# Expert-row gather and combine on GpSimd in the attention phase: a four-tile buffer, earlier route loads and a new order of gathers and combines

A Trainium2 kernel in raw Bass, reviewed for correctness before it was run.

## The reference

~~~python
import numpy as np
import jax
import jax.numpy as jnp
def _softmax(x, axis=-1):
    return jax.nn.softmax(x, axis=axis)
def _gelu(x):
    return jax.nn.gelu(x, approximate=True)
def _silu(x):
    return jax.nn.silu(x)
def _sigmoid(x):
    return jax.nn.sigmoid(x)
def _layernorm(x, axis=-1, eps=1e-05):
    m = jnp.mean(x, axis=axis, keepdims=True)
    v = jnp.var(x, axis=axis, keepdims=True)
    return (x - m) / jnp.sqrt(v + eps)
def _scatter_add(tgt, idx, src, axis=0):
    return tgt.at[idx].add(src)
def _segment_sum(src, seg, n):
    return jax.ops.segment_sum(src, seg, n)
kernel_name = 'mk_prb_d1_jaxref_r4_4a2708'
def setup_inputs(seed: int=0):
    np.random.seed(seed)
    _w = jnp.asarray
    def _L0_attn_setup():
        import jax, jax.numpy as jnp
        import numpy as np
        B, S, D_MODEL, H, D = (2, 512, 256, 16, 64)
        SCALE = 1.0 / float(np.sqrt(D))
        def _rope(t, c, s):
            d2 = t.shape[-1] // 2
            t1, t2 = (t[..., :d2], t[..., d2:])
            return jnp.concatenate([t1 * c - t2 * s, t1 * s + t2 * c], axis=-1)
        key = jax.random.key(seed)
        ks = jax.random.split(key, 5)
        x = jax.random.normal(ks[0], (B, S, D_MODEL), jnp.float32)
        qkv_w = jax.random.normal(ks[1], (3 * H * D, D_MODEL), jnp.float32) * 0.02
        out_w = jax.random.normal(ks[2], (D_MODEL, H * D), jnp.float32) * 0.02
        bias_p = jax.random.uniform(ks[3], (H, 1, 1), jnp.float32) * 2.0
        bias_a = jax.random.uniform(ks[4], (H, 1, 1), jnp.float32)
        rope_freqs = 10000.0 ** (-jnp.arange(D // 2, dtype=jnp.float32) / (D // 2))
        return {'x': x, 'qkv_w': qkv_w, 'out_w': out_w, 'bias_p': bias_p, 'bias_a': bias_a, 'rope_freqs': rope_freqs}
    _L0_attn_in = _L0_attn_setup()
    def _L0_ffn_setup():
        import jax, jax.numpy as jnp
        import numpy as np
        key = jax.random.key(seed)
        k1, k2, k3, k4 = jax.random.split(key, 4)
        B, T, M = (4, 512, 256)
        E, F = (16, 1024)
        x = jax.random.normal(k1, (B, T, M), dtype=jnp.float32) * 0.02
        Wg = jax.random.normal(k2, (M, E), dtype=jnp.float32) * 0.02
        w1 = jax.random.normal(k3, (E, M, F), dtype=jnp.float32) * 0.02
        w2 = jax.random.normal(k4, (E, F, M), dtype=jnp.float32) * 0.02
        return {'x': x, 'Wg': Wg, 'w1': w1, 'w2': w2}
    _L0_ffn_in = _L0_ffn_setup()
    _d = {'L0_attn_x': _L0_attn_in['x'], 'L0_attn_qkv_w': _L0_attn_in['qkv_w'], 'L0_attn_out_w': _L0_attn_in['out_w'], 'L0_attn_bias_p': _L0_attn_in['bias_p'], 'L0_attn_bias_a': _L0_attn_in['bias_a'], 'L0_attn_rope_freqs': _L0_attn_in['rope_freqs'], 'L0_ffn_Wg': _L0_ffn_in['Wg'], 'L0_ffn_w1': _L0_ffn_in['w1'], 'L0_ffn_w2': _L0_ffn_in['w2']}
    _x0 = _d['L0_attn_x']
    _d['L0_attn_x'] = jax.random.normal(jax.random.fold_in(jax.random.key(seed), 1), (8, 512, 256), dtype=_x0.dtype)
    del _x0
    return _d
def reference(L0_attn_x, L0_attn_qkv_w, L0_attn_out_w, L0_attn_bias_p, L0_attn_bias_a, L0_attn_rope_freqs, L0_ffn_Wg, L0_ffn_w1, L0_ffn_w2):
    def _L0_attn_ref(x, qkv_w, out_w, bias_p, bias_a, rope_freqs):
        import jax, jax.numpy as jnp
        import numpy as np
        B, S, D_MODEL, H, D = (2, 512, 256, 16, 64)
        SCALE = 1.0 / float(np.sqrt(D))
        def _rope(t, c, s):
            d2 = t.shape[-1] // 2
            t1, t2 = (t[..., :d2], t[..., d2:])
            return jnp.concatenate([t1 * c - t2 * s, t1 * s + t2 * c], axis=-1)
        Bb, Ss, _ = x.shape
        qkv = (x @ qkv_w.T).reshape(Bb, Ss, 3, H, D)
        q = qkv[:, :, 0].transpose(0, 2, 1, 3)
        k = qkv[:, :, 1].transpose(0, 2, 1, 3)
        v = qkv[:, :, 2].transpose(0, 2, 1, 3)
        pos = jnp.arange(Ss, dtype=jnp.float32)
        ang = pos[:, None] * rope_freqs[None, :]
        c = jnp.cos(ang)[None, None]
        s = jnp.sin(ang)[None, None]
        q = _rope(q, c, s)
        k = _rope(k, c, s)
        scores = jnp.einsum('bhqd,bhkd->bhqk', q, k) * SCALE
        p = jnp.maximum(bias_p, 0.01)
        a = jnp.maximum(bias_a, 0.01)
        dist = jnp.abs(pos[None, :] - pos[:, None])
        kb = -p * jnp.log1p(a * dist)
        attn = jax.nn.softmax(scores + kb[None], axis=-1)
        out = jnp.einsum('bhqk,bhkd->bhqd', attn, v)
        out = out.transpose(0, 2, 1, 3).reshape(Bb, Ss, H * D)
        return out @ out_w.T
    def _L0_ffn_ref(x, Wg, w1, w2):
        import jax, jax.numpy as jnp
        import numpy as np
        d = x.shape[-1]
        xr = x.reshape(-1, d)
        S = xr.shape[0]
        E = Wg.shape[1]
        C = (S + E - 1) // E
        gate = jax.nn.softmax(xr @ Wg, axis=-1)
        idx = jnp.argmax(gate, axis=1)
        gates_s = jnp.take_along_axis(gate, idx[:, None], axis=1)[:, 0]
        onehot = jax.nn.one_hot(idx, E, dtype=jnp.int32)
        loc = jnp.sum((jnp.cumsum(onehot, axis=0) - 1) * onehot, axis=1)
        valid = loc < C
        loc_pad = jnp.minimum(loc, C)
        dispatched = jnp.zeros((E, C + 1, d), dtype=x.dtype).at[idx, loc_pad].set(xr)
        dispatched = dispatched[:, :C]
        h = jax.nn.relu(jnp.einsum('ecm,emf->ecf', dispatched, w1))
        expert_out = jnp.einsum('ecf,efm->ecm', h, w2)
        gathered = expert_out[idx, jnp.minimum(loc, C - 1)]
        combined = gathered * (gates_s * valid.astype(x.dtype))[:, None]
        return combined.reshape(x.shape)
    x = L0_attn_x
    xn = _layernorm(x, axis=-1)
    x = x + _L0_attn_ref(xn, L0_attn_qkv_w, L0_attn_out_w, L0_attn_bias_p, L0_attn_bias_a, L0_attn_rope_freqs) + _L0_ffn_ref(xn, L0_ffn_Wg, L0_ffn_w1, L0_ffn_w2)
    return x
_drawn_inputs = setup_inputs
def setup_inputs(seed=0):
    import zlib
    import numpy as np
    out = dict(_drawn_inputs(seed))
    spreads = {}
    factors = {'L0_attn_rope_freqs': 64.0,
     'L0_ffn_Wg': 3.836,
     'L0_ffn_w1': 4.492,
     'L0_ffn_w2': 3.725,
     'L0_attn_bias_p': 2.733,
     'L0_attn_bias_a': 3.211}
    for name, (base, spread) in spreads.items():
        noise = np.random.default_rng([zlib.crc32(name.encode()), seed]).standard_normal(out[name].shape)
        drawn = base * np.exp(spread * noise) if base else spread * noise
        out[name] = jnp.asarray(drawn.astype(out[name].dtype))
    for name, factor in factors.items():
        out[name] = (out[name] * factor).astype(out[name].dtype)
    return out
~~~

## The kernel before

This version passed the check below.

Parts that the change does not touch are left out, as marked.

~~~python
import math
from contextlib import ExitStack
import concourse.bass as bass
from concourse import mybir
F32 = mybir.dt.float32
F16 = mybir.dt.float16
I32 = mybir.dt.int32
U32 = mybir.dt.uint32
ALU = mybir.AluOpType
ACT = mybir.ActivationFunctionType
AX_X = mybir.AxisListType.X
P = 128
BANK = 512
NB, S, M = 8, 512, 256
H, D = 16, 64
E, F, C = 16, 1024, 256
TOK = NB * S
NT = TOK // P
TPB = S // P
KT = M // P
NG, HG = 4, 4
SW = S + (TPB - 1) * P
EPS = 1e-5
TWO_PI_PARTS = (6.28125, 0.0019340515136718750, 1.2554228305816650e-06, 3.8192e-10)
INV_TWO_PI = 0.15915494309189535
PI_BELOW = 3.1415925
ROUND = 12582912.0
P_SCALE = 16384.0
LOG_P_SCALE = math.log(P_SCALE)
PAIRS = NG * HG * TPB // 2
EARLY_SCATTERS = 24
FILLS = 6
# ... lines 33 to 48 left out
def layer(nc, x, qkv_w, out_w, bias_p, bias_a, rope_freqs, wg, w1, w2, out):
    x_tiles = x.rearrange("b (t p) m -> p (b t) m", p=P)
    xt_dram = nc.dram_tensor("xt_dram", (NB, P, 2 * KT * S), F16, kind="Internal").ap()
    slots_dram = nc.dram_tensor("slots_dram", (E * C, M), F32, kind="Internal").ap()
    expert_dram = nc.dram_tensor("expert_dram", (E * C, M), F32, kind="Internal").ap()
    source_dram = nc.dram_tensor("source_dram", (NB, P, TPB), U32, kind="Internal").ap()
    gate_dram = nc.dram_tensor("gate_dram", (NB, P, TPB), F32, kind="Internal").ap()
    with ExitStack() as whole:
        def keep(name, shape, dt=F32):
            return whole.enter_context(nc.sbuf_tensor(name, shape, dt))
        def sem(name):
            return whole.enter_context(nc.semaphore(name))
# ... lines 61 to 73 left out
        with ExitStack() as early:
            raw = early.enter_context(nc.sbuf_tensor("raw", [P, 2, 2, 2048], F32))
            xa = early.enter_context(nc.sbuf_tensor("xa", [P, NT, M], F32))
            scatter_to = early.enter_context(nc.sbuf_tensor("scatter_to", [P, NT], U32))
# ... lines 78 to 96 left out
def prepare(nc, sem, x_tiles, qkv_w, out_w, bias_p, bias_a, rope_freqs, wg, w1, w2, xt_dram, slots_dram,
            source_dram, gate_dram, ident, wt, wot, trig, scale, inverse, score_scale, y_scale, coef,
            slope, strips, raw, xa, scatter_to, scattered, ld_we):
    GROUPS = 4
    GT = NT // GROUPS
    nsin, cos, sin = (trig[:, i, :] for i in range(3))
    with ExitStack() as ctx:
        def sb(name, shape, dt=F32):
            return ctx.enter_context(nc.sbuf_tensor(name, shape, dt))
# ... lines 106 to 135 left out
        psx = [ctx.enter_context(nc.psum_tensor(f"psx{i}", [P, KT, S], F32)) for i in range(2)]
        psw = [ctx.enter_context(nc.psum_tensor(f"psw{i}", [P, BANK], F32)) for i in range(2)]
        psg = ctx.enter_context(nc.psum_tensor("psg", [P, BANK], F32))
        psn = ctx.enter_context(nc.psum_tensor("psn", [P, BANK], F32))
# ... lines 140 to 156 left out
        NW = 3 * H * D // P * KT // 4
        NWO = H * D // P // 2
# ... lines 159 to 165 left out
        def _(sp):
            for b in range(NB):
                sp.dma_start(xa[:, b * TPB:(b + 1) * TPB, :], x_tiles[:, b * TPB:(b + 1) * TPB, :]).then_inc(ld_x[b], 16)
                if b == 0:
                    for q in range(4):
                        sp.dma_start(freq[32 * q:32 * q + 32, :], rope_freqs.unsqueeze(1)).then_inc(ld_small, 16)
                    sp.dma_start(wg_sb[:], wg.rearrange("(k p) e -> p k e", p=P)).then_inc(ld_small, 16)
                    sp.dma_start(slope[:], bias_a.rearrange("h a b -> (a b) h").to_broadcast([P, H])).then_inc(ld_small, 16)
                    sp.dma_start(raw_p[:], bias_p.rearrange("h a b -> (a b) h").to_broadcast([P, H])).then_inc(ld_small, 16)
            for b in range(NB):
                sp.wait_ge(xt_lo, b + 1)
# ... lines 177 to 182 left out
                elif b < 6:
                    rows = slots_dram[(b - 2) * 1024:(b - 1) * 1024, :].rearrange("(p r) m -> p r m", p=P)
                    sp.dma_start(rows, zeros[:].unsqueeze(1).to_broadcast([P, 8, M])).then_inc(slots_zeroed, 16)
            sp.wait_ge(routed, 1)
            sp.dma_start(source_dram.rearrange("b p t -> p b t"), gather_from[:].rearrange("p (b t) -> p b t", b=NB)).then_inc(routes_stored, 16)
            sp.dma_start(gate_dram.rearrange("b p t -> p b t"), gate[:].rearrange("p (b t) -> p b t", b=NB)).then_inc(routes_stored, 16)
            sp.wait_ge(w_ps, NW + NWO)
            for r in range(2):
# ... lines 191 to 196 left out
        @block.gpsimd
        def _(pool):
            nc.gpsimd.memset(zeros[:], 0.0).then_inc(zero_ready, 1)
            nc.gpsimd.memset(ones[:], 1.0).then_inc(pool_chain, 1)
            nc.gpsimd.memset(onesh[:], 1.0).then_inc(pool_chain, 1)
            nc.gpsimd.memset(ident[:], 0.0).then_inc(pool_chain, 1)
            pool.wait_ge(pool_chain, 3)
            nc.gpsimd.affine_select(out=ident[:], in_=ident[:], compare_op=ALU.not_equal, fill=1.0, base=0,
                                    pattern=[[-1, P]], channel_multiplier=1).then_inc(const_ready, 1)
            nc.gpsimd.affine_select(out=before[:], in_=onesh[:], compare_op=ALU.is_gt, fill=0.0, base=0,
                                    pattern=[[1, P]], channel_multiplier=-1).then_inc(const_ready, 1)
            nc.gpsimd.iota(pos[:], pattern=[[1, S]], base=0, channel_multiplier=0).then_inc(const_ready, 1)
            nc.gpsimd.iota(iota_e[:], pattern=[[0, NT], [1, E]], base=0, channel_multiplier=0).then_inc(const_ready, 1)
            nc.gpsimd.iota(strips[:, 0, :].bitcast(I32), pattern=[[1, SW]], base=-(SW - S),
                           channel_multiplier=-1).then_inc(dist_ready, 1)
            for g in range(GROUPS):
                pool.wait_ge(rstd_ready, g + 1)
                for t in range(g * GT + GT - 2, g * GT + GT):
                    nc.gpsimd.tensor_scalar(xa[:, t, :], xa[:, t, :], moments[:, t, 0:1], sd[:, 1, t:t + 1],
                                            ALU.subtract, ALU.mult).then_inc(xn_pool, 1)
            pool.wait_ge(slots_zeroed, 64)
            pool.wait_ge(routed, 1)
            pool.wait_ge(xn_ready, NT - 2 * GROUPS)
            pool.wait_ge(xn_pool, 2 * GROUPS)
            for t in range(EARLY_SCATTERS):
                scatter(nc, slots_dram, scatter_to, xa, t).then_inc(scattered, 16)
# ... lines 223 to 270 left out
        def _(dve):
# ... lines 272 to 369 left out
            link(nc.vector.tensor_scalar(col[:, 6, :], col[:, 6, :], -1.0, 1.0, ALU.mult, ALU.add))
            nc.vector.tensor_tensor(gate[:], col[:, 6, :], col[:, 2, :], ALU.mult).then_inc(routed, 1)
            dve.wait_ge(sin_ready, 3)
            link(nc.vector.tensor_tensor(cos, cos, cos, ALU.mult))
# ... lines 374 to 386 left out
        def _(pe):
# ... lines 388 to 397 left out
            for b in range(NB):
                if b >= 2:
                    pe.wait_ge(xt_lo, b - 1)
                g = b * TPB // GT
                pe.wait_ge(xn_ready, g * (GT - 2) + (TPB if b % 2 == 0 else GT - 2))
                if b % 2:
                    pe.wait_ge(xn_pool, 2 * g + 2)
# ... lines 405 to 447 left out
def experts(nc, sem, w1, w2, slots_dram, expert_dram, ident, raw, xa, scatter_to, scattered, ld_w, xt_dram, xcur, x_loaded):
    FT = F // P
    CT = C // P
    SCALING = 10
    with ExitStack() as ctx:
        def sb(name, shape, dt=F32):
            return ctx.enter_context(nc.sbuf_tensor(name, shape, dt))
# ... lines 455 to 471 left out
        psd = ctx.enter_context(nc.psum_tensor("psd", [P, KT, C], F32))
        psh = [ctx.enter_context(nc.psum_tensor(f"psh{i}", [P, BANK], F32)) for i in range(4)]
        pso = [ctx.enter_context(nc.psum_tensor(f"pso{i}", [P, CT, M], F32)) for i in range(2)]
        psn = ctx.enter_context(nc.psum_tensor("psn_e", [P, BANK], F32))
# ... lines 476 to 492 left out
        def there(e):
            return not isinstance(e, int) or 0 <= e < E
        def wait(eng, s, v):
            if not isinstance(v, int) or v > 0:
                eng.wait_ge(s, v)
        @block.sync
        def _(sp):
# ... lines 500 to 513 left out
            sp.dma_start(xcur[:].rearrange("p h k s -> p (h k s)"), xt_dram[0]).then_inc(x_loaded, 16)
        @block.gpsimd
        def _(pool):
            nc.gpsimd.memset(onesf[:], 1.0).then_inc(ones_ready, 1)
            for t in range(EARLY_SCATTERS, NT):
                scatter(nc, slots_dram, scatter_to, xa, t).then_inc(scattered, 16)
            def store(n, r):
                e = 2 * n + r
                pool.wait_ge(o_sb, e + 1)
                pool.dma_start(eo_v[e], eo[:, r]).then_inc(o_stored[r], 16)
            over_experts(store)
            for r in range(2):
                pool.wait_ge(o_stored[r], 16 * (E // 2))
        @block.scalar
        def _(act):
            def w2_high(n, r, half):
                e = 2 * n + r
                if half == 0:
                    act.wait_ge(scaling, SCALING * (e + 1))
                    wait(act, o_ps, e - 1)
                cols = slice(half * 1024, half * 1024 + 1024)
                nc.scalar.activation(whi[:, r, 1, cols], raw[:, r, 1, cols], ACT.Copy, scale=scale[:, r, 1:2]).then_inc(w2_hi, 1)
            def hidden(n, r, q):
                e = 2 * n + r
                if q == 0:
                    wait(act, o_ps, e - 1)
                act.wait_ge(h_ps, 4 * e + q + 1)
                nc.scalar.activation(hid[:, r, 0, 2 * q:2 * q + 2, :], psh[q][:].rearrange("p (f c) -> p f c", f=2), ACT.Relu).then_inc(h_hi, 1)
            def rows_high(n, r):
                e = 2 * n + r
                wait(act, h_ps, 4 * e - 4)
                act.wait_ge(d_ps, e + 1)
                nc.scalar.copy(dt[:, r, 0], psd[:]).then_inc(d_hi, 1)
            def squares(n, r):
                e = 2 * n + r
                wait(act, n2_ready, e - 1)
                for w in range(2):
                    act.wait_ge(ld_w[r][w], 16 * n + 16)
                    wait(act, sq_done, 2 * e + w)
                    nc.scalar.activation(junk[:], raw[:, r, w, :], ACT.Square, accum_out=wsq[:, r, w:w + 1]).then_inc(sq_done, 1)
            def rows_out(n, r):
                e = 2 * n + r
                act.wait_ge(o_ps, e + 1)
                wait(act, o_stored[r], 16 * n)
                nc.scalar.activation(eo[:, r], pso[r][:], ACT.Copy, scale=un[:, r, 0:1]).then_inc(o_sb, 1)
            def one(n, r):
# ... lines 560 to 576 left out
        def _(dve):
            def scales(n, r):
# ... lines 579 to 585 left out
                link(nc.vector.tensor_copy(n2[:], psn[:, 0:2]))
                wait(dve, w2_hi, 2 * e - 2)
                power_of_two(link, nc, n2[:], expo[:], scale[:, r, :], inverse[:])
                wait(dve, o_sb, e - 1)
                link(nc.vector.tensor_tensor(un[:, r, :], inverse[:, 0:1], inverse[:, 1:2], ALU.mult))
                assert c[0] == SCALING
            def w1_high(n, r):
                e = 2 * n + r
                wait(dve, h_ps, 4 * e - 4)
                nc.vector.tensor_scalar(whi[:, r, 0, :], raw[:, r, 0, :], scale[:, r, 0:1], None, ALU.mult).then_inc(w1_hi, 1)
            def weight_low(n, r, w, half):
                e = 2 * n + r
                if half == 0:
                    if w == 0:
                        dve.wait_ge(w1_hi, e + 1)
                    else:
                        dve.wait_ge(w2_hi, 2 * e + 2)
                cols = slice(half * 1024, (half + 1) * 1024)
                nc.vector.scalar_tensor_tensor(out=wlo[:, r, w, cols], in0=raw[:, r, w, cols], scalar=scale[:, r, w:w + 1],
                                               in1=whi[:, r, w, cols], op0=ALU.mult, op1=ALU.subtract).then_inc((w1_lo, w2_lo)[w], 1)
# ... lines 606 to 634 left out
        def _(pe):
            PARTS = ((0, 0), (0, 1), (1, 0))
            split = (whi, wlo)
            pe.wait_ge(ones_ready, 1)
            def turn_rows(n, r):
                e = 2 * n + r
                pe.wait_ge(ld_rows[r], 16 * n + 16)
                wait(pe, d_lo, e)
                for k in range(KT):
                    for t in range(CT):
                        last = nc.tensor.transpose(psd[:, k, t * P:(t + 1) * P], rows[:, r, t, k * P:(k + 1) * P], ident[:])
                last.then_inc(d_ps, 1)
            def norms(n, r):
                e = 2 * n + r
                pe.wait_ge(sq_done, 2 * e + 2)
                wait(pe, scaling, SCALING * e)
                nc.tensor.matmul(psn[:, 0:2], onesf[:], wsq[:, r, :], start=True, stop=True).then_inc(n2_ready, 1)
            def hidden(n, r):
# ... lines 653 to 655 left out
                for q in range(4):
                    wait(pe, h_lo, 4 * e + q - 3)
                    for f in range(2):
                        m = 0
# ... lines 660 to 666 left out
            def rows_out(n, r):
                e = 2 * n + r
                pe.wait_ge(w2_lo, 2 * e + 2)
                wait(pe, o_sb, e - 1)
                for t in range(CT):
                    m = 0
# ... lines 673 to 678 left out
                            m += 1
                last.then_inc(o_ps, 1)
            def one(n, r):
                e = 2 * n + r
                if there(e):
                    hidden(n, r)
                before_rows = isinstance(e, int) and e < 0
                if before_rows:
                    norms(n + 1, r)
                if there(e + 1):
                    turn_rows(n + r, 1 - r)
                if there(e):
                    rows_out(n, r)
                if there(e + 2) and not before_rows:
                    norms(n + 1, r)
            over_experts(one, lead=1)
def attention(nc, sem, x, out, xt_dram, xcur, x_loaded, expert_dram, source_dram, gate_dram, ident, wt, wot, trig,
              score_scale, y_scale, strips):
    with ExitStack() as ctx:
        def sb(name, shape, dt=F32):
            return ctx.enter_context(nc.sbuf_tensor(name, shape, dt))
        proj = sb("proj", [P, S])
        prods = sb("prods", [P, 4, S])
        rot = sb("rot", [P, 2, S])
        parts = sb("parts", [P, 5, 2, 2, S], F16)
        val = [sb(f"val_{n}", [P, 4, TPB, HG * D], F16) for n in ("hi", "lo")]
        neg_max = sb("neg_max", [P, 6])
        prob = sb("prob", [P, 3, 2, S])
        sums = sb("sums", [P, 2, 2, HG])
        sums_pe = sb("sums_pe", [P, 2, 2, 2])
        rsum = sb("rsum", [P, 8])
        pt_pe = sb("pt_pe", [P, 2, 2, 2, TPB, P], F16)
        pt_dma = sb("pt_dma", [P, 2, 2, 2, TPB, P], F16)
        prob_parts = sb("prob_parts", [P, 2, 2, 2, S], F16)
        ctxt = sb("ctxt", [P, 2 * HG * D])
        ctx_parts = sb("ctx_parts", [P, 2, TPB, HG * D], F16)
        ot = sb("ot", [P, 2, TPB, 2, P], F16)
        yacc = sb("yacc", [P, TPB, M])
        res = sb("res", [P, TPB, M])
        got = sb("got", [P, 2, M])
        source = sb("source", [P, TPB], U32)
        gate = sb("gate_now", [P, TPB])
        prods0 = [prob[:, 0:2].rearrange("p s q n -> p (s q) n"),
                  pt_pe[:].rearrange("p r a q k c -> p (r a q k c)").bitcast(F32).rearrange("p (i s) -> p i s", i=4)]
        ps_s = [ctx.enter_context(nc.psum_tensor(f"ps_s{i}", [P, BANK], F32)) for i in range(HG)]
        ps_t = ctx.enter_context(nc.psum_tensor("ps_t", [P, 2, BANK], F32))
        ps_o = ctx.enter_context(nc.psum_tensor("ps_o", [P, BANK], F32))
        ps_x = ctx.enter_context(nc.psum_tensor("ps_x", [P, BANK], F32))
        chain = sem("chain_c")
        residual_loaded, y_stored = sem("residual_loaded"), sem("y_stored")
        routes_loaded = sem("routes_loaded")
        gathered = sem("gathered")
        weighted, combined = sem("weighted"), sem("combined")
        scored = sem("scored")
        negated = sem("negated")
        exp_done = sem("exp_done")
        turned, turned_hi, turned_lo = sem("turned"), sem("turned_hi"), sem("turned_lo")
        prob_hi, prob_lo = sem("prob_hi"), sem("prob_lo")
        turned_by_dma = [sem(f"turned_by_dma{r}") for r in range(2)]
        pv_done = sem("pv_done")
        ctx_read = sem("ctx_read")
        ctx_hi, ctx_lo, ctx_turned = sem("ctx_hi"), sem("ctx_lo"), sem("ctx_turned")
        filled, x_free = sem("filled"), sem("x_free")
        val_hi = sem("val_hi")
        shifted, sums_scaled = sem("max_shifted"), sem("sums_scaled")
        multiplied, rotated = sem("multiplied"), sem("rotated")
        parts_hi, parts_lo = sem("parts_hi"), sem("parts_lo")
        FIRST_FILLS = [(F, "qk", i) for F in range(2) for i in range(4)] + [(F, "v", i) for F in range(2) for i in range(2)]
        POSITIONS = (("qk", 0), ("qk", 1), ("v", 0), ("v", 1), ("qk", 2), ("qk", 3), ("y", 0), ("y", 1))
        QUADS = NG * TPB
        def fills_before(b, l):
            n = 2 * FILLS + PAIRS * b + l
            n = n - (min(max(l - 6, 0), 2) if b == 0 else 2)
            if b == NB - 1:
                n -= sum(m // 8 >= 2 and m % 8 < FILLS for m in range(l))
            return n
        def y_fills(b, j):
            return fills_before(b, 8 * j + 8)
        def wait(eng, s, v):
            if v > 0:
                eng.wait_ge(s, v)
        def ahead(b, j):
            return None if b == NB - 1 and j >= 2 else 4 * b + j + 2
        def fill_at(b, l):
            j, k = divmod(l, 8)
            what, i = POSITIONS[k]
            if what == "y":
                return (what, i, None) if b or j else None
            return (what, i, ahead(b, j)) if ahead(b, j) else None
        def over_quads(quad):
            for n in range(NB * QUADS):
                quad(n, *divmod(n, QUADS))
        block = ctx.enter_context(nc.Block())
        @block.sync
        def _(sp):
            def turn_probs(n):
                wait(sp, pv_done, 2 * (n - 1))
                sp.wait_ge(prob_lo, n + 1)
                sp.dma_start_transpose(pt_dma[:, n % 2].rearrange("p a q k c -> p (a q k) c"),
                                       prob_parts[:, n % 2].rearrange("p a q s -> p (a q s)")).then_inc(turned_by_dma[n % 2], 16)
            def turn_context(group):
                wait(sp, filled, y_fills(*divmod(group, NG)))
                sp.wait_ge(ctx_lo, 2 * group + 2)
                sp.dma_start_transpose(ot[:].rearrange("p a t k c -> p (a t k) c"),
                                       ctx_parts[:].rearrange("p a t c -> p (a t c)")).then_inc(ctx_turned, 16)
            def load_x(b):
                sp.dma_start(xcur[:].rearrange("p h k s -> p (h k s)"), xt_dram[b]).then_inc(x_loaded, 16)
            def load_routes(b):
                wait(sp, combined, 2 * b)
                sp.dma_start(source[:], source_dram[b]).then_inc(routes_loaded, 16)
                sp.dma_start(gate[:], gate_dram[b]).then_inc(routes_loaded, 16)
            def quad(n, b, q):
                if n >= 6 and n % 4 == 2:
                    turn_context(n // 4 - 1)
                if q == 5 and b < NB - 1:
                    load_routes(b + 1)
                if q == 7 and b < NB - 1:
                    sp.wait_ge(filled, fills_before(b, 14))
                    load_x(b + 1)
                if n:
                    turn_probs(n - 1)
            load_routes(0)
            over_quads(quad)
            turn_probs(NB * QUADS - 1)
            turn_context(NB * NG - 1)
            sp.wait_ge(x_free, fills_before(NB - 1, PAIRS) + 2)
            sp.dma_start(out[NB - 1].rearrange("(t p) m -> p t m", p=P), yacc[:]).then_inc(y_stored, 16)
            sp.wait_ge(y_stored, 16 * NB)
        @block.gpsimd
        def _(pool):
            def multiply(F, fills):
                pool.wait_ge(x_free, fills)
                pool.wait_ge(rotated, 2 * F + 1)
                nc.gpsimd.tensor_tensor(prods[:, 0:2, :], proj[:].unsqueeze(1).to_broadcast([P, 2, S]), trig[:, 1:3, :],
                                        ALU.mult).then_inc(multiplied, 1)
            def rotate(F, w, fills):
                pool.wait_ge(x_free, fills)
                if w:
                    pool.wait_ge(multiplied, F)
                pool.wait_ge(parts_lo, 2 * F + w)
                nc.gpsimd.tensor_tensor(rot[:], prods[:, 0:2, :], prods[:, 2:4, :], ALU.add).then_inc(rotated, 1)
            def low(F, w):
                pool.wait_ge(parts_hi, 2 * F + w + 1)
                nc.gpsimd.tensor_tensor(parts[:, (2 * F + w) % 5, 1], rot[:], parts[:, (2 * F + w) % 5, 0], ALU.subtract).then_inc(parts_lo, 1)
            def prob_low(n):
                if n < 0:
                    return
                pool.wait_ge(prob_hi, n + 1)
                nc.gpsimd.tensor_tensor(prob_parts[:, n % 2, 1], prob[:, (2 * n + 1) % 3], prob_parts[:, n % 2, 0],
                                        ALU.subtract).then_inc(prob_lo, 1)
            def context_lo(unit):
                if unit < 0:
                    return
                two = slice(2 * (unit % 2), 2 * (unit % 2) + 2)
                pool.wait_ge(ctx_hi, unit + 1)
                nc.gpsimd.tensor_tensor(ctx_parts[:, 1, two].rearrange("p t c -> p (t c)"), ctxt[:],
                                        ctx_parts[:, 0, two].rearrange("p t c -> p (t c)"), ALU.subtract).then_inc(ctx_lo, 1)
            def gather(b, half):
                if half == 0:
                    pool.wait_ge(routes_loaded, 32 * b + 32)
                wait(pool, combined, 2 * b + half)
                for i in range(2):
                    nc.gpsimd.indirect_dma_start(
                        got[:, i, :], None, expert_dram[:, :],
                        bass.IndirectOffsetOnAxis(ap=source[:, 2 * half + i:2 * half + i + 1], axis=0),
                        bounds_check=E * C - 1, oob_is_err=False).then_inc(gathered, 16)
            def combine(b, half):
                pool.wait_ge(gathered, 64 * b + 32 * half + 32)
                pool.wait_ge(residual_loaded, 16 * b + 16)
                two = slice(2 * half, 2 * half + 2)
                nc.gpsimd.tensor_tensor(got[:], got[:], gate[:, two].unsqueeze(2).to_broadcast([P, 2, M]), ALU.mult).then_inc(weighted, 1)
                pool.wait_ge(weighted, 2 * b + half + 1)
                nc.gpsimd.tensor_tensor(res[:, two, :], res[:, two, :], got[:], ALU.add).then_inc(combined, 1)
            def group(b, j):
                g = NG * b + j
                F = ahead(b, j)
                prob_low(4 * g)
                if b == 0 and j == 0:
                    combine(0, 1)
                if b < NB - 1 and j:
                    if j > 1:
                        combine(b + 1, j - 2)
                    if j < 3:
                        gather(b + 1, j - 1)
                if F:
                    rotate(F, 0, fills_before(b, 8 * j) + 2)
                context_lo(2 * g - 1)
                prob_low(4 * g + 1)
                if F:
                    multiply(F, fills_before(b, 8 * j) + 5)
                if F:
                    low(F, 0)
                prob_low(4 * g + 2)
                if F:
                    rotate(F, 1, fills_before(b, 8 * j) + 6)
                prob_low(4 * g + 3)
                if F:
                    low(F, 1)
                context_lo(2 * g)
            gather(0, 0)
            rotate(1, 0, FIRST_FILLS.index((1, "qk", 1)) + 1)
            low(1, 0)
            multiply(1, FIRST_FILLS.index((1, "qk", 2)) + 1)
            rotate(1, 1, FIRST_FILLS.index((1, "qk", 3)) + 1)
            low(1, 1)
            combine(0, 0)
            gather(0, 1)
            for b in range(NB):
                for j in range(NG):
                    group(b, j)
            context_lo(2 * NB * NG - 1)
        @block.scalar
        def _(act):
            def read_k(F, fill):
                act.wait_ge(filled, fill + 1)
                wait(act, multiplied, F - 1)
                nc.scalar.copy(proj[:], ps_x[:]).then_inc(x_free, 1)
            def read_val(F, i, fill):
                act.wait_ge(filled, fill + 1)
                nc.scalar.copy(val[0][:, F % 4, 2 * i:2 * i + 2, :], ps_x[:].rearrange("p (t n) -> p t n", t=2)).then_inc(val_hi, 1)
            def read_fill(b, l):
                kind = fill_at(b, l)
                if kind and kind[0] == "qk" and kind[1] == 2:
                    read_k(kind[2], fills_before(b, l))
                elif kind and kind[0] == "v":
                    read_val(kind[2], kind[1], fills_before(b, l))
            def high(F, w):
                act.wait_ge(rotated, 2 * F + w + 1)
                wait(act, scored, 16 * (F - 2 + w))
                source = prods0[w][:, 0:2, :] if F == 0 else rot[:]
                nc.scalar.copy(parts[:, (2 * F + w) % 5, 0], source).then_inc(parts_hi, 1)
            def turned_high(n):
                act.wait_ge(turned, n + 1)
                wait(act, pv_done, 2 * (n - 1))
                nc.scalar.activation(pt_pe[:, n % 2, 0].rearrange("p q k c -> p q (k c)"), ps_t[:],
                                     ACT.Copy, scale=P_SCALE).then_inc(turned_hi, 1)
            def prob_high(n):
                act.wait_ge(exp_done, 4 * n + 4)
                wait(act, turned_by_dma[n % 2], 16 * (n // 2))
                nc.scalar.copy(prob_parts[:, n % 2, 0], prob[:, (2 * n + 1) % 3]).then_inc(prob_hi, 1)
            def exponentials(n, u):
                s, q = 2 * n + u // 2, u % 2
                if u < 2:
                    act.wait_ge(negated, 4 * n + u + 1)
                    total = sums_pe[:, n // 2 % 2, n % 2, u:u + 1]
                else:
                    act.wait_ge(shifted, n + 1)
                    total = sums[:, n // 2 % 2, n % 2, u:u + 1]
# ... lines 927 to 936 left out
            def context_hi(unit):
                two = slice(2 * (unit % 2), 2 * (unit % 2) + 2)
                act.wait_ge(ctx_read, unit + 1)
                if unit % 2 == 0:
                    wait(act, ctx_turned, 8 * unit)
                nc.scalar.copy(ctx_parts[:, 0, two].rearrange("p t c -> p (t c)"), ctxt[:]).then_inc(ctx_hi, 1)
            def load_residual(b):
                act.dma_start(res[:], x[b].rearrange("(t p) m -> p t m", p=P)).then_inc(residual_loaded, 16)
            def quad(n, b, q):
                read_fill(b, 2 * q)
# ... lines 947 to 980 left out
        def _(dve):
# ... lines 982 to 985 left out
            def read_q(F, i, to):
                if F >= 2:
                    dve.wait_ge(rotated, 2 * F + i // 2)
                half = i % 2
                table = (trig[:, 1:3, :], trig[:, 0:2, :])[half]
                nc.vector.tensor_tensor(to[:, 2 * half:2 * half + 2, :], ps_x[:].unsqueeze(1).to_broadcast([P, 2, S]), table,
                                        ALU.mult).then_inc(x_free, 1)
            def read_y(b, l, i, fill):
# ... lines 994 to 996 left out
                if l // 8 == 1:
                    dve.wait_ge(combined, 2 * b + 2)
                    wait(dve, y_stored, 16 * b)
                    so_far = res[:, 2 * i:2 * i + 2, :].rearrange("p t m -> p (t m)")
                nc.vector.scalar_tensor_tensor(out=part, in0=ps_x[:], scalar=y_scale[:, 0:1], in1=so_far,
                                               op0=ALU.mult, op1=ALU.add).then_inc(x_free, 1)
            def read_fill(b, l):
                kind = fill_at(b, l)
# ... lines 1005 to 1011 left out
            def negate(n, j, t, u):
# ... lines 1013 to 1015 left out
                if q == 0 and s >= 3:
                    if s % 2:
                        dve.wait_ge(turned, (s - 3) // 2 + 1)
                    else:
                        dve.wait_ge(prob_lo, (s - 3) // 2 + 1)
                i = 2 * (s % 3) + q
                nc.vector.tensor_tensor_reduce(prob[:, s % 3, q, :], ps_s[u][:], strips[:, HG * j + u, start:start + S],
                                               score_scale[:, 0:1], 3.0e38, ALU.add, ALU.min,
                                               neg_max[:, i:i + 1]).then_inc(negated, 1)
            def pair_low(n):
# ... lines 1026 to 1029 left out
            def read_context(unit):
# ... lines 1031 to 1033 left out
                dve.wait_ge(chain, unit + 1)
                wait(dve, ctx_lo, unit)
                nc.vector.tensor_tensor(ctxt[:].rearrange("p (i d) -> p i d", d=D), ps_o[:].rearrange("p (i d) -> p i d", d=D),
                                        rsum[:].unsqueeze(2).to_broadcast([P, 8, D]), ALU.mult).then_inc(ctx_read, 1)
            def quad(n, b, q):
                j, t = divmod(q, TPB)
# ... lines 1040 to 1052 left out
            def rotate_first(w):
                dve.wait_ge(x_free, 2 * w + 2)
                nc.vector.tensor_tensor(prods0[w][:, 0:2, :], prods0[w][:, 0:2, :], prods0[w][:, 2:4, :], ALU.add).then_inc(rotated, 1)
            def first_low(w):
                dve.wait_ge(parts_hi, w + 1)
                nc.vector.tensor_tensor(parts[:, w, 1], prods0[w][:, 0:2, :], parts[:, w, 0], ALU.subtract).then_inc(parts_lo, 1)
            for w in range(2):
                for half in range(2):
                    dve.wait_ge(filled, FIRST_FILLS.index((0, "qk", 2 * w + half)) + 1)
                    read_q(0, 2 * w + half, prods0[w])
                rotate_first(w)
            for half in range(2):
                dve.wait_ge(filled, FIRST_FILLS.index((1, "qk", half)) + 1)
                read_q(1, half, prods)
                first_low(half)
            dve.wait_ge(filled, FIRST_FILLS.index((1, "qk", 3)) + 1)
            dve.wait_ge(rotated, 3)
# ... lines 1070 to 1080 left out
        def _(pe):
            PARTS = ((0, 0), (0, 1), (1, 0))
            def fill(kind, b, l, fill):
                what, k, F = kind
                wait(pe, x_free, fill)
                if what == "qk":
                    c = k // 2 * H * D + F % NG * HG * D + k % 2 * P
# ... lines 1088 to 1093 left out
                elif what == "v":
                    c = 2 * H * D + F % NG * HG * D
                    for i in range(2):
                        t = (2 * k + i) * P
                        m = 0
                        for kt in range(KT):
                            for x, a in PARTS:
                                last = nc.tensor.matmul(ps_x[:, i * M:(i + 1) * M], xcur[:, x, kt, t:t + P],
                                                        wt[a][:, kt, c:c + HG * D], start=(m == 0), stop=(m == 3 * KT - 1))
                                m += 1
                else:
                    g = (l // 8 - 1) % 4
                    for i in range(2):
# ... lines 1107 to 1122 left out
            def scores(n, t):
                F = n // TPB
# ... lines 1125 to 1127 left out
                for i, (f, a, c) in enumerate(passes):
                    for h in range(HG):
                        rows = slice(32 * h, 32 * h + 32)
                        if i == 0:
                            wait(pe, negated, 4 * (n - 1) + h + 1)
                        last = nc.tensor.matmul(ps_s[h][:], parts[rows, 2 * F % 5, a, f, t * P:(t + 1) * P],
                                                parts[rows, (2 * F + 1) % 5, c, f, :], start=(i == 0), stop=(i == 5))
                        if i == 5:
                            last.then_inc(scored, 1)
            def transposes(n):
                wait(pe, turned_lo, n)
                for q in range(2):
                    pe.wait_ge(exp_done, 4 * n + q + 1)
# ... lines 1141 to 1144 left out
            def values(n, pair):
                if n % 2 == 0:
                    wait(pe, ctx_read, n // 2)
                if pair == 0:
                    pe.wait_ge(turned_lo, n + 1)
                else:
                    pe.wait_ge(turned_by_dma[n % 2], 16 * (n // 2 + 1))
                pt = (pt_pe, pt_dma)[pair]
# ... lines 1153 to 1185 left out
_INS = ['L0_attn_x', 'L0_attn_qkv_w', 'L0_attn_out_w', 'L0_attn_bias_p', 'L0_attn_bias_a', 'L0_attn_rope_freqs',
        'L0_ffn_Wg', 'L0_ffn_w1', 'L0_ffn_w2']
_OUTS = [((8, 512, 256), 'float32')]
def kernel(**inputs):
# ... lines 1190 to 1195 left out
    for name in _INS:
        a = _np.ascontiguousarray(inputs[name])
        arrays[f"in_{name}_dram"] = a
        args.append(nc.dram_tensor(f"in_{name}_dram", a.shape, _mybir.dt.from_np(a.dtype), kind="ExternalInput").ap())
    for i, (shape, dtype) in enumerate(_OUTS):
        dt = _mybir.dt.from_np(_np.dtype(dtype))
        args.append(nc.dram_tensor(f"out_{i}_dram", shape, dt, kind="ExternalOutput").ap())
# ... lines 1203 to 1207 left out
~~~

## The change

The change fetches the expert outputs of the next batch earlier, so that the indirect DMAs are hidden behind attention work. `got` grows from two token tiles to four, which gives each half of a batch its own slots. The routes of batch b+1 are loaded at quad 1 instead of quad 5, both halves are gathered in groups 0 and 1, and they are combined into the residual in groups 2 and 3. In the prologue both gathers are issued before the two combines.

~~~diff
--- before.py
+++ after.py
@@ -714,9 +714,9 @@
         ctx_parts = sb("ctx_parts", [P, 2, TPB, HG * D], F16)
         ot = sb("ot", [P, 2, TPB, 2, P], F16)
         yacc = sb("yacc", [P, TPB, M])
         res = sb("res", [P, TPB, M])
-        got = sb("got", [P, 2, M])
+        got = sb("got", [P, TPB, M])
         source = sb("source", [P, TPB], U32)
         gate = sb("gate_now", [P, TPB])
         prods0 = [prob[:, 0:2].rearrange("p s q n -> p (s q) n"),
                   pt_pe[:].rearrange("p r a q k c -> p (r a q k c)").bitcast(F32).rearrange("p (i s) -> p i s", i=4)]
@@ -789,9 +789,9 @@
                 sp.dma_start(gate[:], gate_dram[b]).then_inc(routes_loaded, 16)
             def quad(n, b, q):
                 if n >= 6 and n % 4 == 2:
                     turn_context(n // 4 - 1)
-                if q == 5 and b < NB - 1:
+                if q == 1 and b < NB - 1:
                     load_routes(b + 1)
                 if q == 7 and b < NB - 1:
                     sp.wait_ge(filled, fills_before(b, 14))
                     load_x(b + 1)
@@ -833,34 +833,31 @@
                 pool.wait_ge(ctx_hi, unit + 1)
                 nc.gpsimd.tensor_tensor(ctx_parts[:, 1, two].rearrange("p t c -> p (t c)"), ctxt[:],
                                         ctx_parts[:, 0, two].rearrange("p t c -> p (t c)"), ALU.subtract).then_inc(ctx_lo, 1)
             def gather(b, half):
-                if half == 0:
-                    pool.wait_ge(routes_loaded, 32 * b + 32)
-                wait(pool, combined, 2 * b + half)
-                for i in range(2):
+                pool.wait_ge(routes_loaded, 32 * b + 32)
+                wait(pool, combined, 2 * b + half - 1)
+                for i in range(2 * half, 2 * half + 2):
                     nc.gpsimd.indirect_dma_start(
                         got[:, i, :], None, expert_dram[:, :],
-                        bass.IndirectOffsetOnAxis(ap=source[:, 2 * half + i:2 * half + i + 1], axis=0),
+                        bass.IndirectOffsetOnAxis(ap=source[:, i:i + 1], axis=0),
                         bounds_check=E * C - 1, oob_is_err=False).then_inc(gathered, 16)
             def combine(b, half):
                 pool.wait_ge(gathered, 64 * b + 32 * half + 32)
                 pool.wait_ge(residual_loaded, 16 * b + 16)
                 two = slice(2 * half, 2 * half + 2)
-                nc.gpsimd.tensor_tensor(got[:], got[:], gate[:, two].unsqueeze(2).to_broadcast([P, 2, M]), ALU.mult).then_inc(weighted, 1)
+                nc.gpsimd.tensor_tensor(got[:, two, :], got[:, two, :], gate[:, two].unsqueeze(2).to_broadcast([P, 2, M]), ALU.mult).then_inc(weighted, 1)
                 pool.wait_ge(weighted, 2 * b + half + 1)
-                nc.gpsimd.tensor_tensor(res[:, two, :], res[:, two, :], got[:], ALU.add).then_inc(combined, 1)
+                nc.gpsimd.tensor_tensor(res[:, two, :], res[:, two, :], got[:, two, :], ALU.add).then_inc(combined, 1)
             def group(b, j):
                 g = NG * b + j
                 F = ahead(b, j)
                 prob_low(4 * g)
-                if b == 0 and j == 0:
-                    combine(0, 1)
-                if b < NB - 1 and j:
-                    if j > 1:
+                if b < NB - 1:
+                    if j < 2:
+                        gather(b + 1, j)
+                    else:
                         combine(b + 1, j - 2)
-                    if j < 3:
-                        gather(b + 1, j - 1)
                 if F:
                     rotate(F, 0, fills_before(b, 8 * j) + 2)
                 context_lo(2 * g - 1)
                 prob_low(4 * g + 1)
@@ -880,10 +877,11 @@
             low(1, 0)
             multiply(1, FIRST_FILLS.index((1, "qk", 2)) + 1)
             rotate(1, 1, FIRST_FILLS.index((1, "qk", 3)) + 1)
             low(1, 1)
+            gather(0, 1)
             combine(0, 0)
-            gather(0, 1)
+            combine(0, 1)
             for b in range(NB):
                 for j in range(NG):
                     group(b, j)
             context_lo(2 * NB * NG - 1)
~~~

## The check

The check is the build for the chip, then a run in the instruction-level simulator with its race detector on. The run must end, and the outputs must be finite and agree with the reference within bounds. The ways it can end:

A. it passes
B. a data race: two accesses to the same memory (SBUF, PSUM or DRAM) that nothing orders, a PSUM bank conflict among them
C. a semaphore race: a wait that different increments can meet, or an increment or clear that is not ordered with a wait and can change what the wait sees
D. deadlock or hang: instructions wait on each other for ever, whether the build finds the cycle, the simulator stops, or the run times out
E. NaN or inf turns up in an output or on the way
F. wrong values: finite, but they differ from the reference by more than the check allows
G. a read of memory that was never written or still holds another tile's data, or an access out of bounds
H. the build refuses the kernel: no space, an operand or instruction that the hardware rules do not allow, or a check of the builder such as low-precision accumulation
I. the chip stops the program with an error

## The review, before the run

**Completion count of the gathers (least trusted).** All gathers increment one semaphore, `gathered`, by 16 per indirect DMA, with two DMAs per half. `combine` waits for `64 * b + 32 * half + 32`.

Before the change, `gather(b, 1)` waited for `combined` to reach 2b+1. That count is reached only after `combine(b, 0)` has waited for 64b+32. At most two gathers were then in flight, and each wait asked for everything issued so far.

Now the wait is `wait(pool, combined, 2 * b + half - 1)`.
- For b=0, half=1 the value is 0, so no wait is emitted. The prologue issues `gather(0, 0)`, later `gather(0, 1)`, and only then runs `combine(0, 0)`. Up to 64 increments are outstanding when it waits for 32.
- In steady state, `gather(b + 1, 0)` runs in group 0 and `gather(b + 1, 1)` in group 1. The second waits for `combined` >= 2(b+1), which batch b's combines already met. `combine(b + 1, 0)` in group 2 then waits for 64(b+1)+32 with 64 increments possibly pending.

The Trainium skill's page "DMA: Bandwidth & Descriptors" says that DMAs in flight on one semaphore can fill each other's counts, because the 16 engines finish independently. It asks for one semaphore per in-flight slot. Here 32 could be 16 from tile 0, 8 from tile 1 and 8 from tile 2. `combine(0, 0)` would then read `got[:, 0:2, :]` before tile 1 has landed. Sharing the GpSimd queue does not order completions.

Code elsewhere avoids this pattern: `ld_x[b]`, `o_stored[r]`, `turned_by_dma[r]` and `ld_rows[r]` each have one semaphore per slot. The half-1 wait asks for the full 64(b+1), so it is sound. Only the half-0 waits are ambiguous, once per batch. One semaphore per half would close it.

**Reuse of `got`.** `gather(b, 0)` waits for 2b-1, which is `combine(b-1, 0)`. `gather(b, 1)` waits for 2b, which is `combine(b-1, 1)`. Each half's last reader is finished, so this is safe.

**`source` and `gate`.** `load_routes(b+1)` waits for `combined` >= 2(b+1). All gathers and combines of batch b are over by then. `routes_loaded` has two DMAs per batch and is awaited in full at 32b+32. Safe.

**Deadlock.** SP reaches quad 1 of batch b after `turn_probs(16b-1)`, which needs `prob_lo` = 16b. Pool issued `combine(b, 1)` earlier, in group(b-1, 3). Pool's gather in group(b, 0) follows `prob_low(16b)`. SP issues the load before `turn_probs(16b)`, so nothing circles. For b=0 both combines stand in Pool's prologue and need only `load_routes(0)`, the gathers and the first residual load, on which `combine(0, 0)` already depended.

**`res`.** The combines of batch b+1 stay in groups 2 and 3, after the same `residual_loaded` wait. DVE still waits for `combined` >= 2b+2. The only combine that moves is `combine(0, 1)`, and it moves earlier. Safe.

**Totals.** `weighted` and `combined` end at 16, `gathered` at 512, `routes_loaded` at 256. The last batch issues no gather, as it should.

**Space.** `got` costs 2 KiB more per partition. The attention buffers come to about 110.8 KB. The visible long-lived ones (`strips` 57,344 bytes, the split weights about 32 KB, `trig`, `xcur`, `ident`) come to about 101 KB, with some shapes inferred. The sum is near 212,000 of about 212,992 usable bytes. That is tight but appears to fit.

**Shapes and numerics.** `got[:, two, :]` and the gate broadcast are both [P, 2, M]. The index column `source[:, i:i + 1]` matches slot i. The arithmetic is unchanged. If the simulator lands the DMAs in order, the values would be right, so a race check should object before any comparison.

Chances: A 7%, B 12%, C 72%, D 2%, E 0.5%, F 1%, G 1%, H 4%, I 0.5%.

Forecast: C.

## The result

The version failed with a semaphore race.

~~~text
SemaphoreRace: Pool (I-4616) waits for semaphore $176 gathered >= 32, which can be met by Pool (I-4590) (incremented it to 16), Pool (I-4593) (incremented it to 32) and also by Pool (I-4611) (incremented it to 48), Pool (I-4614) (incremented it to 64): on hardware the wait may pass after either.
~~~

## The repair

A later version passed the same check. Against the failing version:

~~~diff
--- before.py
+++ after.py
@@ -721,19 +721,19 @@
         prods0 = [prob[:, 0:2].rearrange("p s q n -> p (s q) n"),
                   pt_pe[:].rearrange("p r a q k c -> p (r a q k c)").bitcast(F32).rearrange("p (i s) -> p i s", i=4)]
         ps_s = [ctx.enter_context(nc.psum_tensor(f"ps_s{i}", [P, BANK], F32)) for i in range(HG)]
         ps_t = ctx.enter_context(nc.psum_tensor("ps_t", [P, 2, BANK], F32))
         ps_o = ctx.enter_context(nc.psum_tensor("ps_o", [P, BANK], F32))
         ps_x = ctx.enter_context(nc.psum_tensor("ps_x", [P, BANK], F32))
         chain = sem("chain_c")
         residual_loaded, y_stored = sem("residual_loaded"), sem("y_stored")
         routes_loaded = sem("routes_loaded")
-        gathered = sem("gathered")
+        gathered = [sem(f"gathered{half}") for half in range(2)]
         weighted, combined = sem("weighted"), sem("combined")
         scored = sem("scored")
         negated = sem("negated")
         exp_done = sem("exp_done")
         turned, turned_hi, turned_lo = sem("turned"), sem("turned_hi"), sem("turned_lo")
         prob_hi, prob_lo = sem("prob_hi"), sem("prob_lo")
         turned_by_dma = [sem(f"turned_by_dma{r}") for r in range(2)]
         pv_done = sem("pv_done")
         ctx_read = sem("ctx_read")
@@ -784,19 +784,19 @@
             def load_x(b):
                 sp.dma_start(xcur[:].rearrange("p h k s -> p (h k s)"), xt_dram[b]).then_inc(x_loaded, 16)
             def load_routes(b):
                 wait(sp, combined, 2 * b)
                 sp.dma_start(source[:], source_dram[b]).then_inc(routes_loaded, 16)
                 sp.dma_start(gate[:], gate_dram[b]).then_inc(routes_loaded, 16)
             def quad(n, b, q):
                 if n >= 6 and n % 4 == 2:
                     turn_context(n // 4 - 1)
-                if q == 1 and b < NB - 1:
+                if q == 2 and b < NB - 1:
                     load_routes(b + 1)
                 if q == 7 and b < NB - 1:
                     sp.wait_ge(filled, fills_before(b, 14))
                     load_x(b + 1)
                 if n:
                     turn_probs(n - 1)
             load_routes(0)
             over_quads(quad)
             turn_probs(NB * QUADS - 1)
@@ -834,50 +834,50 @@
                 nc.gpsimd.tensor_tensor(ctx_parts[:, 1, two].rearrange("p t c -> p (t c)"), ctxt[:],
                                         ctx_parts[:, 0, two].rearrange("p t c -> p (t c)"), ALU.subtract).then_inc(ctx_lo, 1)
             def gather(b, half):
                 pool.wait_ge(routes_loaded, 32 * b + 32)
                 wait(pool, combined, 2 * b + half - 1)
                 for i in range(2 * half, 2 * half + 2):
                     nc.gpsimd.indirect_dma_start(
                         got[:, i, :], None, expert_dram[:, :],
                         bass.IndirectOffsetOnAxis(ap=source[:, i:i + 1], axis=0),
-                        bounds_check=E * C - 1, oob_is_err=False).then_inc(gathered, 16)
+                        bounds_check=E * C - 1, oob_is_err=False).then_inc(gathered[half], 16)
             def combine(b, half):
-                pool.wait_ge(gathered, 64 * b + 32 * half + 32)
+                pool.wait_ge(gathered[half], 32 * b + 32)
                 pool.wait_ge(residual_loaded, 16 * b + 16)
                 two = slice(2 * half, 2 * half + 2)
                 nc.gpsimd.tensor_tensor(got[:, two, :], got[:, two, :], gate[:, two].unsqueeze(2).to_broadcast([P, 2, M]), ALU.mult).then_inc(weighted, 1)
                 pool.wait_ge(weighted, 2 * b + half + 1)
                 nc.gpsimd.tensor_tensor(res[:, two, :], res[:, two, :], got[:, two, :], ALU.add).then_inc(combined, 1)
             def group(b, j):
                 g = NG * b + j
                 F = ahead(b, j)
                 prob_low(4 * g)
-                if b < NB - 1:
-                    if j < 2:
-                        gather(b + 1, j)
-                    else:
-                        combine(b + 1, j - 2)
                 if F:
                     rotate(F, 0, fills_before(b, 8 * j) + 2)
                 context_lo(2 * g - 1)
                 prob_low(4 * g + 1)
                 if F:
                     multiply(F, fills_before(b, 8 * j) + 5)
                 if F:
                     low(F, 0)
                 prob_low(4 * g + 2)
                 if F:
                     rotate(F, 1, fills_before(b, 8 * j) + 6)
                 prob_low(4 * g + 3)
                 if F:
                     low(F, 1)
                 context_lo(2 * g)
+                if b < NB - 1:
+                    if j < 2:
+                        gather(b + 1, j)
+                    else:
+                        combine(b + 1, j - 2)
             gather(0, 0)
             rotate(1, 0, FIRST_FILLS.index((1, "qk", 1)) + 1)
             low(1, 0)
             multiply(1, FIRST_FILLS.index((1, "qk", 2)) + 1)
             rotate(1, 1, FIRST_FILLS.index((1, "qk", 3)) + 1)
             low(1, 1)
             gather(0, 1)
             combine(0, 0)
             combine(0, 1)
~~~

## Which parts matter

Each of these was run through the same check:

- only the part of the repair at lines 793 to 793 (from `if q == 1 and b < NB - 1:`) of the failing version: failed with a semaphore race, as before
- only the part of the repair at lines 855 to 859 (from `if b < NB - 1:`) of the failing version: failed with a semaphore race, as before
- only the part of the repair at lines 875 to 875 (from `gather(0, 0)`) of the failing version: failed with a semaphore race, as before
- the repair without its part at lines 793 to 793 (from `if q == 1 and b < NB - 1:`) of the failing version: passed the check
- the repair without its part at lines 855 to 859 (from `if b < NB - 1:`) of the failing version: failed with a data race ("RaceCondition: Single-core race (core 0) / WRITE(got) without proper synchronization with prior op WRITE(got) that updates gathered0 to 48, but this WRITE only waited on gathered0 >= 32. Both are SDMA packets (numbered per (queue, engine) ring, over the whole run, in the order their producers registered them): prior is packets on SWDGE queue 0 (qPoolDynamic) engines 0,1,2,3,4,5,6,7,8,9,10,11,12,13,14,15 (#52 on engine 0); current is packets on SWDGE queue 0 (qPoolDynamic) engines 0,1,2,3,4,5,6,7,8,9,10,11,12,13,14,15 (#54 on engine 0): same ring (engine ")
- the repair without its part at lines 875 to 875 (from `gather(0, 0)`) of the failing version: deadlocked ("DeadlockException: Deadlock detected! / simulate(): machine quiescent with 44 timeline(s) still parked — deadlock: /   core 0 I-12832: parked on DeviceAcquire { device: Engine { engine: PE, component: WAIT_STAGE }, role: OTHER, parts: DeviceParts { mask: 65535, mode: 0 } }")

## Why

**The fault.** Every gather increments one semaphore, `.then_inc(gathered, 16)`, and each half issues two indirect DMAs. `combine` waits for a partial count of it: `pool.wait_ge(gathered, 64 * b + 32 * half + 32)`. Such a count names a half only if that half must have finished before a later gather begins to count.

Before the change that held. `gather(0, 1)` came after `combine(0, 0)` and waited for `combined` to reach 1. Hence only the first 32 increments could be pending when 32 was awaited.

The change enlarges `got` to four tiles, so that half 1 no longer needs half 0's slots. It relaxes the wait to `wait(pool, combined, 2 * b + half - 1)`. For b = 0, half = 1 this is 0, and the helper emits nothing. The prologue now runs in this order:

1. `gather(0, 0)`: increments to 16 and 32.
2. `gather(0, 1)`: increments to 48 and 64.
3. `combine(0, 0)`: waits for 32.

These are the first four increments of `gathered`, so the numbers in the message fix the instructions. I-4590 and I-4593 belong to half 0, I-4611 and I-4614 to half 1, and I-4616 is the wait of `combine(0, 0)`. Nothing makes half 0 finish before half 1 begins to count.

By reading, the same shape returns in each later batch. `gather(b + 1, 0)` and `gather(b + 1, 1)` run in groups 0 and 1, and `combine(b + 1, 0)` in group 2 waits for 64(b+1)+32 with up to 64 pending. The half-1 wait asks for everything issued so far and is sound.

**What removes it.** Three lines of the repair act together: `gathered = [sem(f"gathered{half}") for half in range(2)]`, `.then_inc(gathered[half], 16)` and `pool.wait_ge(gathered[half], 32 * b + 32)`. On each semaphore, `gather(b, half)` waits until `combined` reaches 2b + half - 1. That means `combine(b-1, half)` is over, and it had waited for 32b. So at most two DMAs are pending on a semaphore, and the wait asks for both. The increments in flight are now tied to the slots being read, which cures the fault; it does not merely quiet the checker. The prologue order `gather(0, 1)`, `combine(0, 0)` stays as it was.

**What has nothing to do with it.** The move of `load_routes` from `q == 1` to `q == 2` is not needed: the repair without it passed, and alone it left the same race.

The move of the gather/combine block to the end of `group` is recorded as two parts, a deletion and an insertion. Each alone left the semaphore race. Leaving one of them out of the repair breaks the program in its own way:

- Without the deletion, the block runs twice per group. `gather(1, 0)` is issued at both ends of group(0, 0), and the second writes `got` over the first. This fits the message: the earlier write takes `gathered0` to 48, while the later one rests only on the 32 that `combine(0, 0)` awaited.
- Without the insertion, no gather or combine exists for batches 1 to 7, so `combined` stops at 2. In code order, the waits for 4 come in batch 1, in `load_routes(2)` on SP and in `dve.wait_ge(combined, 2 * b + 2)`. The combines that would satisfy them are called nowhere. This is a missing increment, not a cycle.

Those two failures therefore say nothing about the original fault.

**Not settled.** The semaphore split alone, with the block left in its old place, was not run. By reading it should remove this race, since the counting argument does not depend on where in `group` the block stands. The full move without the split was not run either; it leaves the prologue, where the race was reported, untouched.

## On a chip

It can do harm on a chip: the wait for 32 may pass on completions of half-1 DMAs while part of half 0 is still landing, so `combine` could multiply stale rows of `got`, or ungated rows could land over the product before it is added. This rests on the Trainium skill's page "DMA: Bandwidth & Descriptors", which says that two DMAs in flight on one semaphore can meet each other's waits and reports stale partitions from this on trn2. Whether this kernel would show wrong values was not run.

## The review in hindsight

The review forecast C and named the cause the tool reported. The deciding step was to evaluate the relaxed wait with numbers: "For b=0, half=1 the value is 0, so no wait is emitted." Together with the new prologue order, that gave 64 increments outstanding against a wait for 32, which are the counts in the message.

It also separated the sound half-1 wait from the ambiguous half-0 wait, and noted that the kernel elsewhere keeps one semaphore per slot. Its suggested remedy, "One semaphore per half would close it", is what the repair does.

Its other closures fit the later run. `got` keeps its four tiles in the repair, so the conclusion that it fits held, and the `wait(pool, combined, 2 * b + half - 1)` reuse guard passed unchanged. The load at `q == 1` also passed, in the run that left that part out, though with the gather/combine block at the end of `group`. No real flaw is visible; the 12% on a data race was a fair reserve, since the early wait would also leave the read of `got` unordered.

## What to carry to other kernels

When a change adds buffer slots so that more DMAs can be in flight, recount every wait on their completion semaphore. When nothing makes the earlier DMAs finish before the later ones begin to count, a wait for less than everything that may be pending no longer says which DMA has landed, even if all come from one queue. Give each slot that can be in flight, or each group of slots awaited together, its own semaphore, wait for its full count, and check that nothing more is issued on it before that wait has passed. A guard that is correct for reuse of the buffer, here on `combined`, may also have been what kept the semaphore counts unambiguous, so relaxing it needs both checks.
